# A change to a kernel

A Trainium2 kernel in raw Bass. Each change is traced through the code before it is run; then its result is given, and at the end why.

## The inputs

From the reference program:

~~~python
kernel_name = 'mk_adj_resnorm_d2_adj_r2_5c8205'
~~~

The reference program's inputs, by name, type and shape:

~~~text
x: float32 [2048, 256]
adj: int32 [2048, 2048]
nodemask: int32 [2048]
L0_gnn_h_target: float32 [2048, 256]
L0_gnn_ln1_scale: float32 [256]
L0_gnn_ln1_bias: float32 [256]
L0_gnn_Wq: float32 [256, 256]
L0_gnn_bq: float32 [256]
L0_gnn_Wk: float32 [256, 256]
L0_gnn_bk: float32 [256]
L0_gnn_Wv: float32 [256, 256]
L0_gnn_bv: float32 [256]
L0_gnn_Wo: float32 [256, 256]
L0_gnn_bo: float32 [256]
L0_gnn_ln2_scale: float32 [256]
L0_gnn_ln2_bias: float32 [256]
L0_gnn_W1: float32 [256, 1024]
L0_gnn_W2: float32 [1024, 256]
L1_gnn_W_w: float32 [256, 256]
L1_gnn_W_b: float32 [256]
L1_gnn_a: float32 [64, 1]
~~~

## The kernel

This version passes the check below. Parts that the changes do not touch are left out, as marked.

~~~python
import concourse.bass as bass
from concourse import mybir
from contextlib import ExitStack
P = 128
N = 2048
D = 256
H = 8
HD = D // H
NT = N // P
NC = D // P
FF = 4 * D
NF = FF // P
VW = HD + 1
PAIRS = NT // 2
NU = NT * NT
NV = NU + 6
NS = 2 * H
EPS = 1e-5
NEG = -1e30
EMPTY = -1e29
SLOPE = 0.2
AR = 4
def build(nc, ln1_sc, ln1_bc, bqc_d, Wbc, x, h_target, adj_s, nodemask, ln1_s, ln1_b, Wq, Wk, bk, Wv, bv, Wo, bo,
# ... lines 24 to 26 left out
    ALU, ACT, AX = mybir.AluOpType, mybir.ActivationFunctionType, mybir.AxisListType
    ds = bass.ds
    with ExitStack() as ctx:
        def sb(name, shape, dt=f32):
            return ctx.enter_context(nc.sbuf_tensor(name, shape, dt))
        def pb(name, shape):
            return ctx.enter_context(nc.psum_tensor(name, shape, f32))
        def sem(name):
            return ctx.enter_context(nc.semaphore(name))
        xs = sb("xs", [P, NT, D])
        ht = sb("ht", [P, NT, D])
        krows = sb("krows", [P, NT, D])
        vrows = sb("vrows", [P, NT, H * VW])
# ... lines 40 to 42 left out
        k_dram = [nc.dram_tensor(f"k_dram{l}", (N, D), f32).ap() for l in range(2)]
        v_dram = [nc.dram_tensor(f"v_dram{l}", (N, H * VW), f32).ap() for l in range(2)]
# ... lines 45 to 53 left out
        bkv = sb("bkv", [P, 2 * D])
        s1bc = sb("s1bc", [P, D])
        b1bc = sb("b1bc", [P, D])
        bobc = sb("bobc", [P, D])
        s2bc = sb("s2bc", [P, D])
        b2bc = sb("b2bc", [P, D])
# ... lines 60 to 71 left out
        before = sb("before", [P, P], bf16)
        nhalf = sb("nhalf", [P, 2 * NT])
        ioc = sb("ioc", [P, P], f16)
        ioh = sb("ioh", [P, NU], bf16)
# ... lines 76 to 83 left out
        mv = sb("mv", [P, 2 * NT, 2])
        ve = sb("ve", [P, 2 * NT])
        rstd = sb("rstd", [P, 2 * NT])
        negmean = sb("negmean", [P, 2 * NT])
        shift = sb("shift", [P, 2 * NT])
        ctx, whole = ExitStack(), ctx
        xstats = sb("xstats", [P, 2 * NT, 6])
# ... lines 91 to 104 left out
        t3 = sb("t3", [1, 1])
        xn = [sb(f"xn{r}", [P, 2, D]) for r in range(2)]
        hT = [sb(f"hT{r}", [P, 2, NC, P]) for r in range(2)]
        bhm = sb("bhm", [P, NC, P])
        ctx, group = ExitStack(), ctx
        adjb = [sb(f"adjb{r}", [P, N], i32) for r in range(AR)]
        ctx.close()
        ctx = ExitStack()
# ... lines 113 to 136 left out
        Z = [sb(f"Z{r}", [P, H * P]) for r in range(2)]
        Y = sb("Y", [P, H * P])
        Pr = [sb(f"Pr{r}", [P, H * P]) for r in range(2)]
        PTs = [sb(f"PTs{r}", [P, H * P]) for r in range(2)]
        mu = sb("mu", [P, H])
        old = [sb(f"old{r}", [P, H]) for r in range(2)]
        dm = [sb(f"dm{r}", [P, H]) for r in range(2)]
        ea = [sb(f"ea{r}", [P, H]) for r in range(2)]
        ctx.close()
        ctx = ExitStack()
        e8 = sb("e8", [P, NT, H])
        w8 = sb("w8", [P, NT, H])
        l8 = sb("l8", [P, NT, H])
        ctxr = sb("ctxr", [P, 2, D])
        tmpr = sb("tmpr", [P, 2, D])
        z = sb("z", [P, 2, D])
        y = sb("y", [P, 2, D])
        yx = sb("yx", [P, 2, D])
        ctxT = sb("ctxT", [P, 2, NC, P])
        yT = sb("yT", [P, NC, 2, P])
        h1 = sb("h1", [P, NF, 2 * P])
        x1s = sb("x1s", [P, 2, D])
        x1T = sb("x1T", [P, 2, NC, P])
        qrow = sb("qrow", [P, 2, D])
        ctx.close()
        ctx = whole
        pS = [pb(f"pS{r}", [P, H * P]) for r in range(2)]
        pPT = pb("pPT", [P, H * P])
        pKT = pb("pKT", [P, 512])
        pO = pb("pO", [P, 512])
        ld_x, ld_h, ld_w, ld_small = sem("ld_x"), sem("ld_h"), sem("ld_w"), sem("ld_small")
        ld_late = sem("ld_late")
        adj_ld = [sem(f"adj_ld{r}") for r in range(AR)]
        adj_used, consts, dconsts, waug = sem("adj_used"), sem("consts"), sem("dconsts"), sem("waug")
        ve_ready, rstd_ready = sem("ve_ready"), sem("rstd_ready")
        xn_ready, ht_done = sem("xn_ready"), sem("ht_done")
        tx_ready, hT_ready = sem("tx_ready"), sem("hT_ready")
        kvp_ready, kv_done = sem("kvp_ready"), sem("kv_done")
        qp_ready, q_done = sem("qp_ready"), sem("q_done")
        kv_stored = [sem("kv_stored0"), sem("kv_stored1")]
        any_ready, pos_ready, pay_ready = sem("any_ready"), sem("pos_ready"), sem("pay_ready")
        oh_ready, oh_used, idx_ready = sem("oh_ready"), sem("oh_used"), sem("idx_ready")
        done_ready, rows_ready = sem("done_ready"), sem("rows_ready")
        vm_ready, vm_done = sem("vm_ready"), sem("vm_done")
        phase = sem("phase")
        carrier = sem("carrier")
        out_done = sem("out_done")
        S = []
        for l in range(2):
            S.append({n: sem(f"{n}_{l}") for n in (
                "k_got0", "k_got1", "v_got0", "v_got1", "m_got0", "m_got1", "q_got0", "q_got1",
                "listed", "vlisted", "mask_ready", "kt_ready", "kt_done", "s_ready", "s_free",
                "y_ready", "z_ready", "exp_done", "ea_done", "pt_ready", "pt_done",
                "pv_done", "merged", "q_clear")})
        M = [{n: sem(f"{n}_m{l}") for n in (
            "w8_ready", "ctx_ready", "ctxT_ready", "ctxT_done", "wo_ready", "ve_ready",
            "rstd_ready", "y_ready", "yT_ready", "yT_done", "h1_ready", "h1_done", "ff_ready",
            "yx_ready", "x1_ready", "x1T_ready", "x1T_done", "h_ready", "h_done",
            "qrT_ready", "qT_done", "parts_ready", "c_ready", "relu_done", "exp_ready", "out_ready")} for l in range(2)]
        block = ctx.enter_context(nc.Block())
        def meet(e, k):
            e.drain().then_inc(phase, 1)
            e.wait_ge(phase, 5 * k)
        NORM_PARTS = [(0, 0, NT), (1, NT, NT + NT // 2), (1, NT + NT // 2, 2 * NT)]
        def load4(engine, table, p, top):
            return nc.values_load_multi_w_load_instructions(
                table[0:1, ds(p, 1), :].rearrange("o p f -> o (p f)"), engines=[engine], min_val=0,
                max_val=top)[1]
        def wait_alone(e, semaphore, value):
            e.wait_ge(semaphore, value)
            e.sem_inc(carrier, 1)
        def heads(ap, w):
            return ap.rearrange("p (h w) -> p h w", w=w)
        def values(ap):
            return heads(ap, VW)[:, :, 0:HD]
        def store_rows(g, l, j, n):
            g.dma_start(k_dram[l].rearrange("(p a) w -> p a w", a=NT)[:, ds(j, n), :],
                        krows[:, ds(j, n), :]).then_inc(kv_stored[l], 16)
            g.dma_start(v_dram[l].rearrange("(p a) w -> p a w", a=NT)[:, ds(j, n), :],
                        vrows[:, ds(j, n), :]).then_inc(kv_stored[l], 16)
        def mean_part(j):
            return qT[:, ds(j, 1), :, :].rearrange("p o c t -> p (o c t)")
        SMALL, LATE = 16 * 9, 16 * 13
        def sync_attention(sp, l):
            s = S[l]
            np_ = sp.value_load(npair[0:1, 0:1], min_val=1, max_val=NU // 2)
            def bring(u, r, j):
                sp.wait_ge(s["s_ready"], u + 1)
                for a in range(4):
                    rows = slice(HD * a, HD * a + HD)
                    sp.dma_start(qz[r][rows, a:H:4, :],
                                 qT[rows, ds(j, 1), :, :].rearrange("p o c t -> p (o c) t")
                                 ).then_inc(s[f"q_got{r}"], 16)
            sp.wait_ge(s["q_clear"], 1)
            tiles = load4(mybir.EngineType.SP, tile4, 0, NT - 1)
            bring(0, 0, tiles[2])
            bring(1, 1, tiles[3])
            with sp.Fori(0, np_) as p:
                tiles = load4(mybir.EngineType.SP, tile4, p + 1, NT - 1)
                bring(p * 2 + 2, 0, tiles[2])
                bring(p * 2 + 3, 1, tiles[3])
            for r in range(2):
                wait_alone(sp, s[f"q_got{r}"], (np_ + 1) * 64)
        @block.sync
        def _(sp):
            sp.dma_start(xs[:, :, :], x.rearrange("(p a) d -> p a d", a=NT)).then_inc(ld_x, 16)
            sp.dma_start(ht[:, :, :], h_target.rearrange("(p a) d -> p a d", a=NT)).then_inc(ld_h, 16)
            adj_v = adj_s.rearrange("(p i j) a -> p i (j a)", i=NT, j=NT)
            sp.wait_ge(ld_small, SMALL)
            for r in range(AR):
                sp.dma_start(adjb[r][:, :], adj_v[:, r, :]).then_inc(adj_ld[r], 16)
            with sp.Fori(1, NT // AR) as it:
                for r in range(AR):
                    sp.wait_ge(adj_used, it * AR + (r + 1 - AR))
                    sp.dma_start(adjb[r][:, :], adj_v[:, ds(it * AR + r, 1), :].rearrange(
                        "p i n -> p (i n)")).then_inc(adj_ld[r], 16)
            with sp.Fori(0, NT // AR) as it:
                sp.wait_ge(kv_done, it * AR + (AR + 2))
                store_rows(sp, 0, it * AR, AR)
            sp.wait_ge(kv_stored[0], 32 * NT // AR)
            meet(sp, 1)
            sync_attention(sp, 0)
            meet(sp, 2)
            with sp.Fori(0, PAIRS) as i:
                sp.wait_ge(M[0]["h_done"], i * 2 + 2)
                store_rows(sp, 1, i * 2, 2)
            sp.wait_ge(kv_stored[1], 32 * PAIRS)
            meet(sp, 3)
            sync_attention(sp, 1)
            meet(sp, 4)
            with sp.Fori(0, PAIRS) as i:
                sp.wait_ge(M[1]["out_ready"], i + 1)
                sp.dma_start(out.rearrange("(p a) d -> p a d", a=NT)[:, ds(i * 2, 2), :],
                             krows[:, ds(i * 2, 2), :]).then_inc(out_done, 16)
            sp.wait_ge(out_done, 16 * PAIRS)
        def pool_attention(g, l):
            s = S[l]
            np_ = g.value_load(npair[0:1, 0:1], min_val=1, max_val=NU // 2)
            def sources(u, r, c):
                wait_alone(g, s["mask_ready"], u + 1)
                wait_alone(g, s["kt_ready"], u + 1)
                g.tensor_copy(urow[r][:, 0:1], srow[:, ds(c, 1)])
                g.tensor_copy(uinv[r][:, :], invalid[:, ds(c, 1)])
                g.tensor_copy(urow[r][:, 1:2], mrow[:, ds(c, 1)]).then_inc(s["listed"], 1)
                wait_alone(g, s["listed"], u + 1)
                g.indirect_dma_start(Mg[r][:, :], None, adj_s,
                                     bass.IndirectOffsetOnAxis(ap=urow[r][:, 1:2], axis=0)
                                     ).then_inc(s[f"m_got{r}"], 16)
                g.indirect_dma_start(Kg[r][:, :], None, k_dram[l],
                                     bass.IndirectOffsetOnAxis(ap=urow[r][:, 0:1], axis=0)
                                     ).then_inc(s[f"k_got{r}"], 16)
            def gather_values(r):
                g.indirect_dma_start(Vg[r][:, :], None, v_dram[l],
                                     bass.IndirectOffsetOnAxis(ap=vrow[r][:, 0:1], axis=0)
                                     ).then_inc(s[f"v_got{r}"], 16)
            def source_values(u, r, c):
                wait_alone(g, s["pv_done"], u + 1)
                g.tensor_copy(vrow[r][:, 0:1], srow[:, ds(c, 1)]).then_inc(s["vlisted"], 1)
                wait_alone(g, s["vlisted"], u + 2)
                gather_values(r)
            first = g.value_load(npair[0:1, 3:4], min_val=0, max_val=NU)
            sources(0, 0, first)
            columns = load4(mybir.EngineType.Pool, col4, 0, NU)
            sources(1, 1, columns[0])
            g.memset(PTs[1][:, :], 0.0)
            g.memset(vrow[1][:, :], 0).then_inc(s["vlisted"], 1)
            wait_alone(g, s["vlisted"], 1)
            gather_values(1)
            source_values(0, 0, first)
            sources(2, 0, columns[1])
            third = g.value_load(npair[0:1, 1:2], min_val=0, max_val=NU)
            sources(3, 1, third)
            with g.Fori(0, np_) as p:
                columns = load4(mybir.EngineType.Pool, col4, p, NU)
                sources(p * 2 + 4, 0, columns[2])
                source_values(p * 2 + 1, 1, columns[0])
                sources(p * 2 + 5, 1, columns[3])
                source_values(p * 2 + 2, 0, columns[1])
            for n in ("m_got", "k_got"):
                for r in range(2):
                    wait_alone(g, s[f"{n}{r}"], (np_ + 2) * 16)
            for r in range(2):
                wait_alone(g, s[f"v_got{r}"], (np_ + 1) * 16)
        @block.gpsimd
        def _(g):
            g.memset(identf[:, :], 0.0)
            g.memset(before[:, :], 1.0)
            g.memset(onesm[:, :], 1.0 / N)
            g.memset(ones16[:, :], 1.0)
            g.memset(nhalf[:, :], -0.5)
            g.memset(ablk[:, :, :], 0.0)
            g.iota(ioc[:, :], [[1, P]], base=0, channel_multiplier=0,
                   allow_small_or_imprecise_dtypes=True)
            g.iota(ioh[:, :], [[1, NT], [0, NT]], base=0, channel_multiplier=0,
                   allow_small_or_imprecise_dtypes=True)
            g.iota(iou[:, :], [[1, NV]], base=0, channel_multiplier=0,
                   allow_small_or_imprecise_dtypes=True)
            g.drain()
            g.affine_select(out=identf[:, :], in_=identf[:, :], compare_op=ALU.not_equal, fill=1.0,
                            base=0, pattern=[[-1, P]], channel_multiplier=1)
            g.affine_select(out=before[:, :], in_=before[:, :], compare_op=ALU.is_ge, fill=0.0,
                            base=-1, pattern=[[1, P]], channel_multiplier=-1)
            g.drain().then_inc(consts, 1)
            for i, (_, lo, hi) in enumerate(NORM_PARTS):
                mine = slice(lo, hi)
                g.wait_ge(ve_ready, i + 1)
                g.tensor_tensor(rstd[:, mine], ve[:, mine], nhalf[:, mine], ALU.pow)
                g.drain()
                g.tensor_tensor(shift[:, mine], negmean[:, mine], rstd[:, mine], ALU.mult
                                ).then_inc(rstd_ready, 1)
            g.memset(vrows[:, :, HD:H * VW:VW], 1.0)
            g.iota(idp1[:, :], [[1, NT], [0, NT]], base=1, channel_multiplier=NT,
                   allow_small_or_imprecise_dtypes=True).then_inc(consts, 1)
            g.wait_ge(ld_small, SMALL)
            g.drain().then_inc(ht_done, 2)
            g.tensor_tensor(bobc[:, :], bobc[:, :], b1bc[:, :], ALU.add)
            g.drain()
            with g.Fori(0, NT // AR) as it:
                for k in range(AR):
                    j = it * AR + k
                    row = ht[:, ds(j, 1), :].rearrange("p o d -> p (o d)")
                    g.wait_ge(xn_ready, j + 1)
                    g.tensor_tensor(row, xn[k % 2][:, 1, :], s1bc[:, :], ALU.mult)
                    g.drain().then_inc(ht_done, 1)
                    g.tensor_tensor(row, row, bobc[:, :], ALU.add)
            meet(g, 1)
            pool_attention(g, 0)
            meet(g, 2)
            m = M[0]
            def average(i):
                for k in range(2):
                    mine = Oacc[:, ds(i * 2 + k, 1), :].rearrange("p o w -> p (o w)")
                    g.tensor_tensor(heads(ctxr[:, k, :], HD), values(mine),
                                    w8[:, ds(i * 2 + k, 1), :].rearrange("p o h -> p (o h)")
                                    .unsqueeze(2).broadcast_to([P, H, HD]), ALU.mult)
                    g.tensor_tensor(heads(tmpr[:, k, :], HD), heads(vmean[:, :], HD),
                                    e8[:, ds(i * 2 + k, 1), :].rearrange("p o h -> p (o h)")
                                    .unsqueeze(2).broadcast_to([P, H, HD]), ALU.mult)
                g.drain()
                g.tensor_tensor(ctxr[:, :, :], ctxr[:, :, :], tmpr[:, :, :], ALU.add
                                ).then_inc(m["ctx_ready"], 1)
            def rsqrt(count):
                g.wait_ge(m["ve_ready"], count)
                g.tensor_tensor(rstd[:, 0:2], ve[:, 0:2], nhalf[:, 0:2], ALU.pow
                                ).then_inc(m["rstd_ready"], 1)
            def residual(i):
                g.wait_ge(m["y_ready"], i + 1)
                g.tensor_tensor(yx[:, :, :], y[:, :, :], xs[:, ds(i * 2, 2), :], ALU.add
                                ).then_inc(m["yx_ready"], 1)
            g.wait_ge(m["w8_ready"], 1)
            average(0)
            g.wait_ge(m["ctxT_ready"], 1)
            average(1)
            g.memset(qrow[:, :, :], 0.0)
            g.drain()
            g.memset(qrow[:, :, 1:D:HD], 1.0)
            rsqrt(1)
            g.memset(krows[:, :, :], 0.0)
            g.drain()
            g.memset(krows[:, :, 0:D:HD], 1.0).then_inc(consts, 1)
            residual(0)
            rsqrt(2)
            with g.Fori(1, PAIRS - 1) as i:
                rsqrt(i * 2 + 1)
                average(i + 1)
                residual(i)
                rsqrt(i * 2 + 2)
            rsqrt(PAIRS * 2 - 1)
            residual(PAIRS - 1)
            rsqrt(PAIRS * 2)
            meet(g, 3)
            pool_attention(g, 1)
# ... lines 409 to 411 left out
            def parts(i):
                for k in range(2):
                    j = ds(i * 2 + k, 1)
                    g.tensor_tensor(heads(krows[:, j, :].rearrange("p o d -> p (o d)"), HD),
                                    values(Oacc[:, j, :].rearrange("p o w -> p (o w)")),
                                    w8[:, j, :].rearrange("p o h -> p (o h)").unsqueeze(2)
                                    .broadcast_to([P, H, HD]), ALU.mult)
                    last = g.tensor_tensor(heads(mean_part(i * 2 + k), HD), heads(vmean[:, :], HD),
                                           e8[:, j, :].rearrange("p o h -> p (o h)")
                                           .unsqueeze(2).broadcast_to([P, H, HD]), ALU.mult)
                last.then_inc(m["parts_ready"], 1)
            def norm(i):
                pair = ds(i * 2, 2)
                wait_alone(g, m["ve_ready"], i + 1)
                g.tensor_tensor(rstd[:, pair], ve[:, pair], nhalf[:, 0:2], ALU.pow)
                g.drain()
                g.tensor_tensor(shift[:, pair], negmean[:, pair], rstd[:, pair], ALU.mult
                                ).then_inc(m["rstd_ready"], 1)
            for i in range(4):
                parts(i)
            with g.Fori(0, PAIRS - 4) as i:
                norm(i)
                parts(i + 4)
            for i in range(PAIRS - 4, PAIRS):
                norm(i)
        def bcast(ap):
            return ap.partition_broadcast(P)
        def act_attention(act, l):
# ... lines 440 to 446 left out
            def keys(u, r):
                act.wait_ge(s["kt_ready"], u + 3)
                act.wait_ge(s["s_ready"], u + 1)
                act.activation(KTs[r][:, :], pKT[:, 0:D], ACT.Copy).then_inc(s["kt_done"], 1)
            def slope(u, r):
                act.wait_ge(s["s_ready"], u + 3)
                act.wait_ge(s["s_free"], u + 2)
                act.activation(Y[:, :], pS[r][:, :], ACT.Copy, scale=SLOPE).then_inc(s["y_ready"], 1)
            def weights(u, r):
                act.wait_ge(s["z_ready"], u + 3)
                act.wait_ge(s["pt_ready"], u + 1)
                act.activation(Pr[r][:, :], Z[r][:, :], ACT.Exp).then_inc(s["exp_done"], 1)
                act.activation(ea[r][:, :], dm[r][:, :], ACT.Exp).then_inc(s["ea_done"], 1)
            def transposed(u, r):
                act.wait_ge(s["pt_ready"], u + 3)
                act.wait_ge(s["pv_done"], u + 1)
                act.activation(PTs[r][:, :], pPT[:, :], ACT.Copy).then_inc(s["pt_done"], 1)
# ... lines 464 to 468 left out
            keys(2, 0)
            with act.Fori(0, np_) as p:
                for r in range(2):
                    u = p * 2 + r
# ... lines 473 to 478 left out
        def _(act):
            def small(dst, src):
                act.dma_start(dst, src).then_inc(ld_small, 16)
            def late(dst, src):
                act.dma_start(dst, src).then_inc(ld_late, 16)
            def rows(w):
                return w.rearrange("(c p) n -> p c n", p=P)
            act.dma_start(wkv[:, :, 0:D], rows(Wk)).then_inc(ld_w, 16)
            act.dma_start(wkv[:, :, D:2 * D], rows(Wv)).then_inc(ld_w, 16)
            act.dma_start(wq[:, :, :], rows(Wq)).then_inc(ld_w, 16)
            small(s1c[:, :], ln1_sc)
            small(b1c[:, :], ln1_bc)
# ... lines 491 to 493 left out
            small(bkv[:, D:2 * D], bcast(bv))
            small(s1bc[:, :], bcast(ln1_s))
            small(b1bc[:, :], bcast(ln1_b))
            small(bobc[:, :], bcast(bo))
            late(bhc[:, :], Wbc)
            for q in range(4):
# ... lines 500 to 511 left out
            def normalise(j, r):
                wait_alone(act, tx_ready, j + 1)
                wait_alone(act, ht_done, j + 1)
                for i, src in enumerate((xs, ht)):
                    last = act.activation(xn[r][:, i, :], src[:, ds(j, 1), :].rearrange("p o d -> p (o d)"),
                                          ACT.Identity, bias=shift[:, ds(j + i * NT, 1)],
                                          scale=rstd[:, ds(j + i * NT, 1)])
                last.then_inc(xn_ready, 1)
            def scale(j, r):
                act.wait_ge(tx_ready, j + 3)
                act.wait_ge(qp_ready, j + 1)
                for i in range(2):
                    for c in range(NC):
                        last = act.activation(
                            hT[r][:, i, c, :], pS[r][:, (2 * i + c) * P:(2 * i + c + 1) * P],
                            ACT.Identity, bias=b1c[:, c:c + 1], scale=s1c[:, c:c + 1])
                last.then_inc(hT_ready, 1)
            def queries(j, r):
                act.wait_ge(qp_ready, j + 3)
                for c in range(NC):
                    last = act.activation(
                        qT[:, ds(j, 1), c, :].rearrange("p o t -> p (o t)"),
                        (pKT, pO)[r][:, c * P:(c + 1) * P],
                        ACT.Identity, bias=bqc[:, c:c + 1], scale=float(HD) ** -0.5)
                last.then_inc(q_done, 1)
            act.wait_ge(rstd_ready, 2)
            for r in range(2):
                normalise(r, r)
            act.wait_ge(ld_small, SMALL)
            act.wait_ge(dconsts, 1)
            scale(0, 0)
            normalise(2, 0)
            act.wait_ge(rstd_ready, len(NORM_PARTS))
            def step(j, r):
                scale(j + 1, 1 - r)
                queries(j, r)
            with act.Fori(0, NT // 2 - 2) as it:
                for r in range(2):
                    step(it * 2 + r, r)
                    normalise(it * 2 + (r + 3), 1 - r)
            step(NT - 4, 0)
            normalise(NT - 1, 1)
            step(NT - 3, 1)
            step(NT - 2, 0)
            queries(NT - 1, 1)
            meet(act, 1)
            act_attention(act, 0)
            meet(act, 2)
            m = M[0]
            act.preload_act_table(ACT.Gelu_apprx_tanh)
            def turned(i, src, dst, ready, done):
                act.wait_ge(m[ready], i + 1)
                act.activation(dst, src, ACT.Copy).then_inc(m[done], 1)
            def turned_ctx(i):
                turned(i, pS[0][:, 0:512], ctxT[:, :, :, :].rearrange("p k c t -> p (k c t)"),
                       "ctxT_ready", "ctxT_done")
            def turned_y(i):
                turned(i, pS[1][:, 0:512], yT[:, :, :, :].rearrange("p c k t -> p (c k t)"),
                       "yT_ready", "yT_done")
            def turned_x1(i):
                act.wait_ge(m["x1_ready"], i + 1)
                act.activation(xs[:, ds(i * 2, 2), :], x1s[:, :, :], ACT.Copy)
                turned(i, pKT[:, :], x1T[:, :, :, :].rearrange("p k c t -> p (k c t)"),
                       "x1T_ready", "x1T_done")
            def turned_q(i):
                turned(i, pKT[:, :], qT[:, ds(i * 2, 2), :, :].rearrange("p k c t -> p (k c t)"),
                       "qrT_ready", "qT_done")
            def gelu(i, part=range(NF // 2)):
                for f in part:
                    act.wait_ge(m["h1_ready"], i * (NF // 2) + (f + 1))
                    act.activation(h1[:, 2 * f:2 * f + 2, :].rearrange("p f t -> p (f t)"),
                                   (pS[1][:, 512:1024], pPT[:, 0:512])[f % 2],
                                   ACT.Gelu_apprx_tanh).then_inc(m["h1_done"], 1)
# ... lines 585 to 589 left out
            turned_y(1)
            with act.Fori(1, PAIRS - 1) as i:
                gelu(i, range(NF // 2 - 1))
                turned_x1(i - 1)
# ... lines 594 to 607 left out
            def exponentials(i):
                e = vrows[:, ds(i * 2, 2), 0:D]
                wait_alone(act, m["c_ready"], i + 1)
                act.activation(e, krows[:, ds(i * 2, 2), :], ACT.Relu, scale=-1.0
                               ).then_inc(m["relu_done"], 1)
                wait_alone(act, m["relu_done"], i + 1)
                act.activation(e, e, ACT.Exp, scale=-1.0).then_inc(m["exp_ready"], 1)
            def normalised(i):
                wait_alone(act, m["rstd_ready"], i + 1)
                for k in range(2):
                    j = i * 2 + k
                    last = act.activation(krows[:, ds(j, 1), :], ht[:, ds(j, 1), :], ACT.Identity,
                                          bias=shift[:, ds(j, 1)], scale=rstd[:, ds(j, 1)])
                last.then_inc(m["out_ready"], 1)
            exponentials(0)
            with act.Fori(0, PAIRS - 1) as i:
                exponentials(i + 1)
                normalised(i)
            normalised(PAIRS - 1)
        def vector_attention(v, l):
# ... lines 628 to 641 left out
            def per_tile(a, j):
                return a[:, ds(j, 1), :].rearrange("p o w -> p (o w)")
            def mask(u, r, half):
                v.wait_ge(s[f"m_got{r}"], half * 16 + 16)
                v.wait_ge(s["s_ready"], u + 1)
                v.tensor_scalar(Mb[r][:, :], Mg[r][:, :], 0.0, uinv[r][:, 0:1], ALU.is_equal, ALU.max
                                ).then_inc(s["mask_ready"], 1)
            def leak(u, r):
                v.wait_ge(s["y_ready"], u + 1)
                v.wait_ge(s["exp_done"], u + 1)
                v.tensor_tensor(Z[r][:, :], pS[r][:, :], Y[:, :], ALU.max).then_inc(s["s_free"], 1)
            def add(u, j):
                mine = per_tile(Oacc, j)
                v.wait_ge(s["pv_done"], u + 3)
                v.tensor_tensor(mine, mine, pO[:, 0:H * VW], ALU.add).then_inc(s["merged"], 1)
            def rescale(u, r, j):
                mine = per_tile(Oacc, j)
                v.wait_ge(s["ea_done"], u + 2)
                v.tensor_tensor(heads(mine, VW), heads(mine, VW),
                                ea[r][:, :].unsqueeze(2).broadcast_to([P, H, VW]), ALU.mult)
            def step(p, r, tiles):
                u = p * 2 + r
                scores = Z[r] if l else pS[r]
                v.wait_ge(s["s_free" if l else "s_ready"], u + 3)
                v.tensor_reduce(mu[:, :], heads(scores[:, :], P), AX.X, ALU.max)
                kept = per_tile(macc, tiles[2])
                v.tensor_copy(old[r][:, :], kept)
                v.drain()
                v.tensor_tensor(kept, mu[:, :], old[r][:, :], ALU.max)
                rescale(u - 2, r, tiles[0])
                v.drain()
                v.wait_ge(s["exp_done"], u + 1)
                v.tensor_tensor(dm[r][:, :], old[r][:, :], kept, ALU.subtract)
                v.tensor_tensor(heads(Z[r][:, :], P), heads(scores[:, :], P),
                                kept.unsqueeze(2).broadcast_to([P, H, P]), ALU.subtract
                                ).then_inc(s["z_ready"], 1)
                if r == 1:
                    v.load(ahead, tile4[0:1, ds(p + 1, 1), :].rearrange("o p f -> o (p f)"))
                add(u - 2, tiles[0])
                if l == 1:
                    leak(u + 1, 1 - r)
# ... lines 683 to 687 left out
            v.load(ahead, tile4[0:1, 0, :])
            with v.Fori(0, np_) as p:
                tiles = [v.snap(a, min_val=0, max_val=NT - 1) for a in ahead]
                for r in range(2):
# ... lines 692 to 699 left out
        def averaging_weights(v, ready):
            sums = Oacc[:, :, :].rearrange("p j (h w) -> p j h w", w=VW)[:, :, :, HD]
            v.tensor_scalar(e8[:, :, :], macc[:, :, :], EMPTY, None, ALU.is_lt)
            v.drain()
            v.tensor_tensor(l8[:, :, :], e8[:, :, :], sums, ALU.add)
            v.tensor_scalar(w8[:, :, :], e8[:, :, :], -1.0, 1.0, ALU.mult, ALU.add)
            v.drain()
            v.reciprocal(l8[:, :, :], l8[:, :, :])
            v.drain()
            v.tensor_tensor(w8[:, :, :], w8[:, :, :], l8[:, :, :], ALU.mult).then_inc(ready, 1)
        def statistics(v, rows, ready):
            v.drain()
            for k in range(2):
                v.bn_stats(stats[:, k, :], rows[:, k, :])
            v.drain()
            for k in range(2):
                v.bn_aggr(mv[:, k, :], stats[:, k, :])
            v.drain()
            v.tensor_scalar(ve[:, 0:2], mv[:, 0:2, 1], EPS, None, ALU.add).then_inc(ready, 1)
        def between(v):
            m = M[0]
            def norm2(i, count):
                v.wait_ge(m["wo_ready"], i + 1)
                v.tensor_tensor(z[:, :, :], pS[0][:, 512:1024].rearrange("p (k d) -> p k d", k=2),
                                ht[:, ds(i * 2, 2), :], ALU.add)
                statistics(v, z, m["ve_ready"])
                v.wait_ge(m["rstd_ready"], count)
                for k in range(2):
                    v.tensor_scalar(y[:, k, :], z[:, k, :], mv[:, k, 0:1], rstd[:, k:k + 1],
                                    ALU.subtract, ALU.mult)
                v.drain()
                for k in range(2):
                    v.scalar_tensor_tensor(y[:, k, :], y[:, k, :], tm[:, ds(i * 2 + k, 1)],
                                           s2bc[:, :], ALU.mult, ALU.mult)
                v.drain()
                for k in range(2):
                    v.scalar_tensor_tensor(y[:, k, :], b2bc[:, :], tm[:, ds(i * 2 + k, 1)],
                                           y[:, k, :], ALU.mult, ALU.add)
                v.drain().then_inc(m["y_ready"], 1)
            def norm3(i, count):
                v.wait_ge(m["yx_ready"], i + 1)
                v.wait_ge(m["ff_ready"], i + 1)
                v.tensor_tensor(z[:, :, :], pPT[:, 512:1024].rearrange("p (k d) -> p k d", k=2),
                                yx[:, :, :], ALU.add)
                statistics(v, z, m["ve_ready"])
                v.wait_ge(m["rstd_ready"], count)
                for k in range(2):
                    v.tensor_scalar(x1s[:, k, :], z[:, k, :], mv[:, k, 0:1], rstd[:, k:k + 1],
                                    ALU.subtract, ALU.mult)
                v.drain().then_inc(m["x1_ready"], 1)
            def values_scores(i):
                for k in range(2):
                    v.wait_ge(m["h_ready"], i * 2 + (k + 1))
                    j, h = i * 2 + k, (pO, pS[1])[k]
                    v.tensor_tensor(values(vrows[:, ds(j, 1), :].rearrange("p o d -> p (o d)")),
                                    heads(h[:, 0:D], HD), heads(bh[:, 0:D], HD), ALU.add)
                    v.tensor_tensor(qrow[:, k, 0:D:HD], h[:, D:D + H], bh[:, D:D + H], ALU.add)
                    v.tensor_tensor(krows[:, ds(j, 1), 1:D:HD].rearrange("p o h -> p (o h)"),
                                    h[:, D + H:D + NS], bh[:, D + H:D + NS], ALU.add)
                    v.drain().then_inc(m["h_done"], 1)
# ... lines 760 to 764 left out
            v.wait_ge(consts, 2)
            with v.Fori(1, PAIRS - 1) as i:
                norm3(i - 1, i * 2 + 1)
                values_scores(i - 1)
# ... lines 769 to 775 left out
        def ending(v):
            m = M[1]
            def average(i):
                pair = krows[:, ds(i * 2, 2), :].rearrange("p k d -> p (k d)")
                v.wait_ge(m["parts_ready"], i + 1)
                v.tensor_tensor(pair, pair, qT[:, ds(i * 2, 2), :, :].rearrange("p k c t -> p (k c t)"),
                                ALU.add).then_inc(m["c_ready"], 1)
            def positive(i):
                v.scalar_tensor_tensor(ht[:, ds(i * 2, 2), :], krows[:, ds(i * 2, 2), :], 0.0,
                                       xs[:, ds(i * 2, 2), :], ALU.max, ALU.add)
            def negative(i):
                v.wait_ge(m["exp_ready"], i + 1)
                v.scalar_tensor_tensor(ht[:, ds(i * 2, 2), :], vrows[:, ds(i * 2, 2), 0:D], -1.0,
                                       ht[:, ds(i * 2, 2), :], ALU.add, ALU.add)
            def moments(i):
                for k in range(2):
                    v.bn_stats(stats[:, k, :], ht[:, ds(i * 2 + k, 1), :].rearrange("p o d -> p (o d)"))
            def gather_moments():
                for k in range(2):
                    v.bn_aggr(mv[:, k, :], stats[:, k, :])
            def hand_over(i):
                v.tensor_scalar(negmean[:, ds(i * 2, 2)], mv[:, 0:2, 0], -1.0, None, ALU.mult)
                v.tensor_scalar(ve[:, ds(i * 2, 2)], mv[:, 0:2, 1], EPS, None, ALU.add
                                ).then_inc(m["ve_ready"], 1)
            averaging_weights(v, m["w8_ready"])
            v.drain()
            average(0)
            v.drain()
            positive(0)
            average(1)
            v.drain()
            with v.Fori(0, PAIRS - 2) as i:
                negative(i)
                positive(i + 1)
                v.drain()
                moments(i)
                average(i + 2)
                v.drain()
                gather_moments()
                v.drain()
                hand_over(i)
            negative(PAIRS - 2)
            positive(PAIRS - 1)
            v.drain()
            moments(PAIRS - 2)
            v.drain()
            gather_moments()
            v.drain()
            hand_over(PAIRS - 2)
            negative(PAIRS - 1)
            v.drain()
            moments(PAIRS - 1)
            v.drain()
            gather_moments()
            v.drain()
            hand_over(PAIRS - 1)
        @block.vector
        def _(v):
            for i, lo, hi in NORM_PARTS:
                v.wait_ge((ld_x, ld_h)[i], 16)
                for n in range(lo, hi):
                    v.bn_stats(xstats[:, n, :], (xs, ht)[i][:, n % NT, :])
                v.drain()
                for n in range(lo, hi):
                    v.bn_aggr(mv[:, n, :], xstats[:, n, :])
                v.drain()
                v.tensor_scalar(negmean[:, lo:hi], mv[:, lo:hi, 0], -1.0, None, ALU.mult)
                v.tensor_scalar(ve[:, lo:hi], mv[:, lo:hi, 1], EPS, None, ALU.add
                                ).then_inc(ve_ready, 1)
            v.wait_ge(ld_small, SMALL)
            v.tensor_scalar(tm[:, :], nmi[:, :], 1.0, None, ALU.is_equal)
            v.tensor_scalar(bqc[:, :], bqc[:, :], float(HD) ** -0.5, None, ALU.mult)
            v.wait_ge(consts, 1)
            v.tensor_copy(identb[:, :], identf[:, :])
            v.tensor_scalar(negi[:, :, :], identf[:, :].unsqueeze(1).broadcast_to([P, 4, P]), NEG,
                            None, ALU.mult)
            v.drain().then_inc(dconsts, 1)
            v.drain().then_inc(kv_done, 2)
            with v.Fori(0, NT // AR) as it:
                def edges(j, k):
                    v.wait_ge(adj_ld[k], it * 16 + 16)
                    v.tensor_reduce(anyf[:, ds(j * NT, NT)],
                                    adjb[k][:, :].rearrange("p (j a) -> p j a", a=P), AX.X, ALU.max,
                                    apply_absolute_value=True).then_inc(adj_used, 1)
                def keys_values(j, r):
                    v.wait_ge(kvp_ready, j + 1)
                    kvp = pPT[:, 512 * r:512 * r + 512]
                    v.scalar_tensor_tensor(krows[:, ds(j, 1), :].rearrange("p o d -> p (o d)"),
                                           kvp[:, 0:D], tm[:, ds(j, 1)], bkv[:, 0:D],
                                           ALU.mult, ALU.add)
                    v.scalar_tensor_tensor(values(vrows[:, ds(j, 1), :].rearrange("p o d -> p (o d)")),
                                           heads(kvp[:, D:2 * D], HD), tm[:, ds(j, 1)],
                                           heads(bkv[:, D:2 * D], HD),
                                           ALU.mult, ALU.add).then_inc(kv_done, 1)
                for k in range(AR):
                    edges(it * AR + k, k)
                    keys_values(it * AR + k, k % 2)
            v.drain()
            v.tensor_scalar(any16[:, :], anyf[:, :], 0.0, None, ALU.is_gt).then_inc(any_ready, 1)
            v.wait_ge(ld_late, LATE)
            for c in range(NC):
                for q in range(4):
                    rows = slice(HD * q, HD * q + HD)
                    for i in range(2):
                        h = i * H + 4 * c + q
# ... lines 881 to 885 left out
            v.scalar_tensor_tensor(place[:, :], pS[0][:, 512:512 + NU], 1.0, any16[:, :],
                                   ALU.add, ALU.mult)
            v.drain()
            v.tensor_scalar(placei[:, :], place[:, :], float(P - 1), None, ALU.add)
# ... lines 890 to 896 left out
            for b in range(NT):
                last = v.scalar_tensor_tensor(pay[:, :, b], hif[:, :], float(b + 1), idp1[:, :],
                                              ALU.is_equal, ALU.mult)
            last.then_inc(pay_ready, 1)
            with v.Fori(0, NT // 2) as it:
                for r in range(2):
                    j = it * 2 + r
                    v.wait_ge(oh_used, j + 1)
                    v.tensor_tensor(oneh[r][:, :, :], ioc[:, :].unsqueeze(1).broadcast_to([P, NT, P]),
# ... lines 906 to 915 left out
            v.drain()
            v.tensor_tensor_scan(incl[:, :], tmp16[:, 0, :], nbf[:, :], 0.0, ALU.mult, ALU.add)
            v.drain()
            v.tensor_tensor(tmp16[:, 0, :], incl[:, :], identf[:, 0:NT], ALU.mult)
            v.tensor_tensor(tmp16[:, 1, :], nbf[:, :], identf[:, 0:NT], ALU.mult)
            v.drain()
            v.tensor_reduce(inclq[:, 0:2], tmp16[:, :, :], AX.X, ALU.add)
# ... lines 923 to 935 left out
            v.tensor_copy(srow[:, 1:], srcf[:, :])
            v.scalar_tensor_tensor(mrow[:, 1:], srcf[:, :], float(NT), ioh[:, :], ALU.mult, ALU.add)
            v.wait_ge(rows_ready, 1)
            tile_of, units_before = pKT[0:1, 0:NV], pO[0:1, 0:NV]
            v.scalar_tensor_tensor(t0[:, :], tile_of, float(NT), iou[0:1, :], ALU.mult, ALU.add)
            v.tensor_scalar(t1[:, :], iou[0:1, :], incl[0:1, NT - 1:NT], None, ALU.is_lt)
            v.tensor_scalar(t2[:, :], tile_of, float(NT - 1), None, ALU.min)
# ... lines 943 to 947 left out
            v.drain()
            v.tensor_tensor(ucol[:, :], t0[:, :], t1[:, :], ALU.mult)
            v.tensor_copy(npair[:, 1:2], t3[:, :])
            v.drain()
# ... lines 952 to 974 left out
        def mean_values(pe):
            for j in range(NT):
                last = pe.matmul(heads(pS[0][:, 0:D], HD), onesm[:, :], values(vrows[:, j, :]),
                                 start=(j == 0), stop=(j == NT - 1))
            last.then_inc(vm_ready, 1)
        def tensor_attention(pe, l):
# ... lines 981 to 986 left out
            def keys_there(u, r, half):
                pe.wait_ge(s[f"k_got{r}"], half * 16 + 16)
                pe.wait_ge(s["kt_done"], u + 1)
            def turn_keys(r):
                for c in range(NC):
                    last = pe.transpose(pKT[:, c * P:(c + 1) * P], Kg[r][:, c * P:(c + 1) * P],
                                        identf[:, :])
                last.then_inc(s["kt_ready"], 1)
# ... lines 995 to 1008 left out
            def weights_there(u):
                pe.wait_ge(s["pt_done"], u + 1)
                pe.wait_ge(s["exp_done"], u + 3)
            def turn_weights(r):
                for h in range(H):
                    last = pe.transpose(pPT[:, h * P:(h + 1) * P], Pr[r][:, h * P:(h + 1) * P],
                                        identf[:, :])
                last.then_inc(s["pt_ready"], 1)
            def values_there(u, r, half):
                pe.wait_ge(s["pt_done"], u + 2)
                pe.wait_ge(s[f"v_got{r}"], half * 16 + 16)
                pe.wait_ge(s["merged"], u + 2)
            def weigh(r):
                for h in range(H):
                    last = pe.matmul(pO[:, h * VW:(h + 1) * VW], PTs[r][:, h * P:(h + 1) * P],
                                     Vg[r][:, h * VW:(h + 1) * VW], start=True, stop=True)
                last.then_inc(s["pv_done"], 1)
# ... lines 1026 to 1030 left out
            turn_keys(0)
            with pe.Fori(0, np_) as p:
                for r in range(2):
                    u = p * 2 + r
# ... lines 1035 to 1043 left out
        def dense(pe):
            m = M[0]
            def turn(dst, rows, order, ready):
                for b, (k, c) in enumerate(order):
                    last = pe.transpose(dst[:, b * P:(b + 1) * P], rows[:, k, c * P:(c + 1) * P],
                                        identf[:, :])
                last.then_inc(ready, 1)
            by_tile = [(k, c) for k in range(2) for c in range(NC)]
            by_chunk = [(k, c) for c in range(NC) for k in range(2)]
            def turn_ctx(i):
                pe.wait_ge(m["ctx_ready"], i + 1)
                turn(pS[0], ctxr, by_tile, m["ctxT_ready"])
            def project_out(i):
                pe.wait_ge(m["ctxT_done"], i + 1)
                for k in range(2):
                    for c in range(NC):
                        last = pe.matmul(pS[0][:, 512 + D * k:512 + D * (k + 1)], ctxT[:, k, c, :],
                                         wo[:, c, :], start=(c == 0), stop=(c == NC - 1))
                last.then_inc(m["wo_ready"], 1)
            def turn_y(i):
                pe.wait_ge(m["y_ready"], i + 1)
                turn(pS[1], y, by_chunk, m["yT_ready"])
            def widen(i, part=range(NF)):
                pe.wait_ge(m["yT_done"], i + 1)
                for f in part:
                    if f % 2 == 0 and f >= 4:
                        pe.wait_ge(m["h1_done"], i * (NF // 2) + (f // 2 - 1))
# ... lines 1071 to 1076 left out
                    if f % 2:
                        last.then_inc(m["h1_ready"], 1)
            def narrow(i, part=range(2 * NF)):
                pe.wait_ge(m["h1_done"], i * (NF // 2) + NF // 2)
                for k, f in [(n // NF, n % NF) for n in part]:
                    last = pe.matmul(pPT[:, 512 + D * k:512 + D * (k + 1)],
                                     h1[:, f, k * P:(k + 1) * P], w2[:, f, :],
                                     start=(f == 0), stop=(f == NF - 1))
                if 2 * NF - 1 in part:
                    last.then_inc(m["ff_ready"], 1)
            def turn_x1(i):
                pe.wait_ge(m["x1_ready"], i + 1)
                pe.wait_ge(m["qT_done"], i + 1)
                turn(pKT, x1s, by_tile, m["x1T_ready"])
            def project_values(i):
                pe.wait_ge(m["x1T_done"], i + 1)
                for k in range(2):
                    for c in range(NC):
                        last = pe.matmul((pO, pS[1])[k][:, 0:D + NS], x1T[:, k, c, :], wwT[:, c, :],
                                         start=(c == 0), stop=(c == NC - 1))
                    last.then_inc(m["h_ready"], 1)
            def turn_queries(i):
                pe.wait_ge(m["h_done"], i * 2 + 2)
                turn(pKT, qrow, by_tile, m["qrT_ready"])
            turn_ctx(0)
            project_out(0)
            turn_ctx(1)
            pe.wait_ge(m["ve_ready"], 1)
            project_out(1)
            turn_y(0)
            widen(0)
            narrow(0)
            turn_y(1)
            with pe.Fori(1, PAIRS - 1) as i:
                widen(i, range(NF - 2))
                turn_x1(i - 1)
# ... lines 1113 to 1133 left out
        def _(pe):
            pe.drain().then_inc(tx_ready, 2)
            pe.drain().then_inc(qp_ready, 2)
            pe.wait_ge(consts, 1)
            pe.wait_ge(ld_w, 16 * 3)
            if True:
                def turn(j, r):
                    pe.wait_ge(xn_ready, j + 1)
                    pe.wait_ge(hT_ready, j + 1)
                    for i in range(2):
                        for c in range(NC):
                            last = pe.transpose(pS[r][:, (2 * i + c) * P:(2 * i + c + 1) * P],
                                                xn[r][:, i, c * P:(c + 1) * P], identf[:, :])
                    last.then_inc(tx_ready, 1)
                def project(j, r):
# ... lines 1149 to 1161 left out
                turn(0, 0)
                with pe.Fori(0, NT // 2 - 1) as it:
                    for r in range(2):
                        turn(it * 2 + (r + 1), 1 - r)
                        project(it * 2 + r, r)
                turn(NT - 1, 1)
                project(NT - 2, 0)
# ... lines 1169 to 1175 left out
            for i in range(NT - 1):
                mine = any16[:, NT * i:NT * (i + 1)]
                last = pe.matmul(pS[0][:, 512 + NT * (i + 1):512 + NU].rearrange("p (n j) -> p n j", j=NT),
                                 ones16[:, :], mine.unsqueeze(1).broadcast_to([P, NT - 1 - i, NT]),
                                 start=False, stop=(i == NT - 2), skip_group_check=True)
            for i in range(NT):
# ... lines 1182 to 1218 left out
def kernel(x, adj, nodemask, L0_gnn_h_target, L0_gnn_ln1_scale, L0_gnn_ln1_bias, L0_gnn_Wq,
# ... lines 1220 to 1225 left out
    def by_chunk(a, width):
        return np.asarray(a).reshape(-1, width).T
# ... lines 1228 to 1239 left out
    args = {k: nc.dram_tensor(f"in_{k}", a.shape, mybir.dt.from_np(a.dtype),
                              kind="ExternalInput").ap() for k, a in host.items()}
    args["out"] = nc.dram_tensor("out_0", (N, D), mybir.dt.float32, kind="ExternalOutput").ap()
# ... lines 1243 to 1246 left out
~~~

## The check

Each version is built for the chip and then run in the instruction-level simulator with its race detector on. The run must end, and the outputs must be finite and agree with the reference within bounds. A version can fail by a data race, a semaphore race, a deadlock, NaN or inf, wrong values, a read of memory that it has not written, or a refusal by the build. The simulator fills memory that was never written with NaN and refuses most reads of bytes that still belong to an earlier tile.

## Change 1, to the kernel above

~~~diff
--- before.py
+++ after.py
@@ -197,7 +197,7 @@
         def meet(e, k):
             e.drain().then_inc(phase, 1)
             e.wait_ge(phase, 5 * k)
-        NORM_PARTS = [(0, 0, NT), (1, NT, NT + NT // 2), (1, NT + NT // 2, 2 * NT)]
+        NORM_PARTS = [(0, 0, AR), (1, NT, NT + AR), (0, AR, NT), (1, NT + AR, 2 * NT)]
         def load4(engine, table, p, top):
             return nc.values_load_multi_w_load_instructions(
                 table[0:1, ds(p, 1), :].rearrange("o p f -> o (p f)"), engines=[engine], min_val=0,
@@ -239,8 +239,11 @@
                 wait_alone(sp, s[f"q_got{r}"], (np_ + 1) * 64)
         @block.sync
         def _(sp):
-            sp.dma_start(xs[:, :, :], x.rearrange("(p a) d -> p a d", a=NT)).then_inc(ld_x, 16)
-            sp.dma_start(ht[:, :, :], h_target.rearrange("(p a) d -> p a d", a=NT)).then_inc(ld_h, 16)
+            for lo, hi in ((0, AR), (AR, NT)):
+                sp.dma_start(xs[:, lo:hi, :], x.rearrange("(p a) d -> p a d", a=NT)[:, lo:hi, :]
+                             ).then_inc(ld_x, 16)
+                sp.dma_start(ht[:, lo:hi, :], h_target.rearrange("(p a) d -> p a d", a=NT)[:, lo:hi, :]
+                             ).then_inc(ld_h, 16)
             adj_v = adj_s.rearrange("(p i j) a -> p i (j a)", i=NT, j=NT)
             sp.wait_ge(ld_small, SMALL)
             for r in range(AR):
@@ -337,28 +340,35 @@
             g.affine_select(out=before[:, :], in_=before[:, :], compare_op=ALU.is_ge, fill=0.0,
                             base=-1, pattern=[[1, P]], channel_multiplier=-1)
             g.drain().then_inc(consts, 1)
-            for i, (_, lo, hi) in enumerate(NORM_PARTS):
-                mine = slice(lo, hi)
-                g.wait_ge(ve_ready, i + 1)
-                g.tensor_tensor(rstd[:, mine], ve[:, mine], nhalf[:, mine], ALU.pow)
+            def rsqrt(n):
+                _, lo, hi = NORM_PARTS[n]
+                g.wait_ge(ve_ready, n + 1)
+                g.tensor_tensor(rstd[:, lo:hi], ve[:, lo:hi], nhalf[:, lo:hi], ALU.pow)
                 g.drain()
-                g.tensor_tensor(shift[:, mine], negmean[:, mine], rstd[:, mine], ALU.mult
+                g.tensor_tensor(shift[:, lo:hi], negmean[:, lo:hi], rstd[:, lo:hi], ALU.mult
                                 ).then_inc(rstd_ready, 1)
+            def residual(j, r):
+                row = ht[:, ds(j, 1), :].rearrange("p o d -> p (o d)")
+                g.wait_ge(xn_ready, j + 1)
+                g.tensor_tensor(row, xn[r][:, 1, :], s1bc[:, :], ALU.mult)
+                g.drain().then_inc(ht_done, 1)
+                g.tensor_tensor(row, row, bobc[:, :], ALU.add)
+            rsqrt(0)
+            rsqrt(1)
+            g.drain().then_inc(ht_done, 2)
             g.memset(vrows[:, :, HD:H * VW:VW], 1.0)
             g.iota(idp1[:, :], [[1, NT], [0, NT]], base=1, channel_multiplier=NT,
                    allow_small_or_imprecise_dtypes=True).then_inc(consts, 1)
             g.wait_ge(ld_small, SMALL)
-            g.drain().then_inc(ht_done, 2)
             g.tensor_tensor(bobc[:, :], bobc[:, :], b1bc[:, :], ALU.add)
             g.drain()
-            with g.Fori(0, NT // AR) as it:
-                for k in range(AR):
-                    j = it * AR + k
-                    row = ht[:, ds(j, 1), :].rearrange("p o d -> p (o d)")
-                    g.wait_ge(xn_ready, j + 1)
-                    g.tensor_tensor(row, xn[k % 2][:, 1, :], s1bc[:, :], ALU.mult)
-                    g.drain().then_inc(ht_done, 1)
-                    g.tensor_tensor(row, row, bobc[:, :], ALU.add)
+            for j in range(2):
+                residual(j, j)
+            rsqrt(2)
+            rsqrt(3)
+            with g.Fori(1, NT // 2) as it:
+                for r in range(2):
+                    residual(it * 2 + r, r)
             meet(g, 1)
             pool_attention(g, 0)
             meet(g, 2)
@@ -541,13 +551,13 @@
             act.wait_ge(dconsts, 1)
             scale(0, 0)
             normalise(2, 0)
-            act.wait_ge(rstd_ready, len(NORM_PARTS))
             def step(j, r):
                 scale(j + 1, 1 - r)
                 queries(j, r)
             with act.Fori(0, NT // 2 - 2) as it:
                 for r in range(2):
                     step(it * 2 + r, r)
+                    act.wait_ge(rstd_ready, len(NORM_PARTS))
                     normalise(it * 2 + (r + 3), 1 - r)
             step(NT - 4, 0)
             normalise(NT - 1, 1)
@@ -831,8 +841,8 @@
             hand_over(PAIRS - 1)
         @block.vector
         def _(v):
-            for i, lo, hi in NORM_PARTS:
-                v.wait_ge((ld_x, ld_h)[i], 16)
+            for n, (i, lo, hi) in enumerate(NORM_PARTS):
+                v.wait_ge((ld_x, ld_h)[i], 16 + 16 * (n // 2))
                 for n in range(lo, hi):
                     v.bn_stats(xstats[:, n, :], (xs, ht)[i][:, n % NT, :])
                 v.drain()
~~~

### Trace

1. The hunks in order.
 - `NORM_PARTS`: three parts become four: x columns 0:4, h columns 16:20, x 4:16, h 20:32.
 - sync: each of the `xs` and `ht` loads becomes two DMAs, rows 0:4 and 4:16. Both halves of `xs` increment `ld_x`, and both halves of `ht` increment `ld_h`.
 - gpsimd: the norm loop becomes `rsqrt(n)` (`ve`, `rstd`, `shift`, `negmean`), and the row loop becomes `residual(j, r)` (`ht`, `xn`, `s1bc`, `bobc`). The `ht_done` +2 moves earlier. Parts 2 and 3 come after rows 0 and 1.
 - scalar: the wait for all of `rstd_ready` moves into the loop, before `normalise`.
 - vector: the load wait becomes `16 + 16 * (n // 2)`.

2. Coverage of `NORM_PARTS`. Columns 0:4, 16:20, 4:16 and 20:32 cover 0..31 once each. In the vector code, `(xs, ht)[i][:, n % NT, :]` maps columns 16..19 to rows 0..3 and columns 20..31 to rows 4..15, so shapes and indices agree. The inner `for n in range(lo, hi)` rebinds `n`, but the wait uses `n` before that and `enumerate` sets it again on the next trip. The wait values are 16 (`ld_x`), 16 (`ld_h`), 32 (`ld_x`), 32 (`ld_h`).

3. The loads. The SP queue issues x rows 0:4, h rows 0:4, x rows 4:16 and h rows 4:16. The printed lines hold no wait between them, so all four can be in flight together. Each slice is `[128, rows, 256]` fp32, so 4 KiB per partition for the first half and 12 KiB for the second. The slowest dimension is 128 on both sides.

4. Question: does `ld_x >= 16` mean that rows 0:4 have landed? The Trainium skill's DMA page states that a DMA with 128 partitions runs on 16 engines, each posting +1 when its own share lands, and that completion is not FIFO per issuing engine. It adds that with two DMAs in flight on one semaphore, a wait meant for the first can be filled by early completions of the second. Example: 15 engines finish the first x DMA and one of them also finishes its share of the second, while engine 15 still carries part of rows 0:4. The count is then 15 + 1 = 16.

5. The wait then passes with some partitions of `xs[:, 0:4, :]` not written, and `v.bn_stats(xstats[:, n, :], ...)` reads them for n = 0..3. The increments that can meet the wait come from two different DMAs, and nothing orders the second DMA's increments after the wait. Before the change each semaphore had one DMA, and 16 was its full total.

6. The same holds for `ld_h`: the n = 1 wait asks for 16 while two DMAs together post 32. The n = 2 and n = 3 waits ask for 32, the full totals, and those are sound. Could a later wait save the early read? The only printed wait on `ld_x` before the n = 0 reads is the one of 16, so nothing closes it.

7. Comparison with other shared semaphores. `ld_small` gathers many DMAs, but the printed waits ask for `SMALL`, the whole total; `ld_w` is waited at `16 * 3`. `adj_ld` has one semaphore per slot, and a refill waits for `adj_used`, which the vector engine raises only after its wait on that slot. Each `q_got` group of four is preceded by a wait on `s_ready`. Its consumer is in left-out lines of tensor_attention, so no more is claimed there. Step 4 is a new pattern among the printed loads.

8. Deadlock around the moved lines. Pool: `rsqrt(0)` and `rsqrt(1)` need `ve_ready` 1 and 2, which the vector engine raises from its first two parts. Then `ht_done` becomes 2 and `rstd_ready` is 2. ACT runs `normalise(0, 0)` and `normalise(1, 1)`, needing `ht_done` 1 and 2 and `tx_ready` 1 and 2 (the tensor engine starts it at 2). `xn_ready` reaches 2. Pool waits for `ld_small`, whose printed loads ACT issues earlier, then does `residual(0, 0)` and `residual(1, 1)`, giving `ht_done` 4. Then `rsqrt(2)` and `rsqrt(3)` need `ve_ready` 3 and 4, for which the vector engine waits only on loads. No cycle appears.

9. ACT on the first loop trip: it = 0, r = 0 runs `step(0, 0)`, waits for `rstd_ready` 4, then `normalise(3, 1)`, which needs `ht_done` 4, already given by Pool. A middle trip, it = 3, r = 1, runs `normalise(10, 0)` and needs `ht_done` 11 = 2 + residuals 0..8. The last trip, it = 5, r = 1, runs `normalise(14, 0)`; `normalise(15, 1)` follows the loop, and `rstd_ready` is already 4. Pool's loop makes rows 2..15, so `ht_done` ends at 18 as before.

10. Does the early `normalise(2, 0)` read unfinished scale columns? It uses columns 2 and 18, in parts 0 and 1, covered by `act.wait_ge(rstd_ready, 2)`. Column 3 would also be covered, and columns 4 and 20 follow the wait for 4. Pool's later writes to `rstd` and `shift` cover 4:16 and 20:32, which do not overlap those reads.

11. Does `residual(0)` overwrite `ht` rows still to be read by the statistics? It writes row 0 and `residual(1, 1)` writes row 1, while parts 2 and 3 read `xs` rows 4:16 and `ht` rows 4:16. Rows 0 and 1 were read by part 1 before `ve_ready` 2. For j ≥ 2, Pool has passed `rsqrt(3)`, so all statistics are complete. ACT's own read of row j is ordered by `xn_ready`. That place is closed.

12. Pool's in-place pair of writes keeps `g.drain().then_inc(ht_done, 1)` between them. `bobc` is prepared after `ld_small` and drained before the first residual. The later inner `rsqrt` and `residual` rebind the Python names only after the first uses, so the later calls get the later bodies. The new slices and operands keep the engines and dtypes of the old ones.

13. Weighing: the remaining hunks hold up, but the waits of 16 on `ld_x` and `ld_h` are each shared by two DMAs in flight. The first of these is met at the vector engine's opening wait. The unordered read of `xs` is a consequence of that wait, so a data race is the second candidate. The ambiguity is in the structure and not in one schedule, so a race detector is expected to report a semaphore race, first on `ld_x` and alike on `ld_h`.

Verdict before the run: it fails with a semaphore race (chance of passing: 7 in 100).

### Result

The version failed with a semaphore race.

~~~text
SemaphoreRace: DVE (I-2125) waits for semaphore $100 ld_x >= 16, which can be met by SP (I-52) (incremented it to 16) and also by SP (I-54) (incremented it to 32): on hardware the wait may pass after either.
~~~

## Trying a fix

Step 4 found it: DVE's wait `ld_x >= 16` can be met by I-52, rows 0:4, or by I-54, rows 4:16, whose increment reaches 32. `ld_h` has the same slip. The second loads must be issued after both first counts; SP waits supply that without new semaphores.

~~~diff
--- before.py
+++ after.py
@@ -241,4 +241,7 @@
         def _(sp):
             for lo, hi in ((0, AR), (AR, NT)):
+                if lo:
+                    sp.wait_ge(ld_x, 16)
+                    sp.wait_ge(ld_h, 16)
                 sp.dma_start(xs[:, lo:hi, :], x.rearrange("(p a) d -> p a d", a=NT)[:, lo:hi, :]
                              ).then_inc(ld_x, 16)
~~~

SP issues rows 4:16 only after both first loads have posted all 16, so nothing from a second load can fill the early DVE waits; the waits for 32 count full totals. The first loads depend on no other engine, so SP cannot block there. The remaining risk is a fault hidden in the reordered Pool work, though `ht_done` 4 still puts the ones in `vrows` before the first store. Chance of passing: 90 in 100.

The patched version passed the check.

The pass confirms that the patch cures the fault. It adds more order than needed: the try's "must be issued after both first counts" is too strong, since a semaphore for each part would need no wait, and the second `xs` load does not need `ld_h`. It gives up the overlap of the first and second loads, and holds the `adjb` loads behind both waits. The patched version was not run on a chip.

## Why change 1 failed

The rule comes from the Trainium skill's DMA page: a DMA's engines finish independently, completion is not FIFO per issuing engine, and while two DMAs that share a semaphore are in flight, a wait for one DMA's count can be met by increments of both, so it does not show that either one's data has landed; the full total of the two does. The page reports stale partitions from this pattern on trn2, so a chip could read stale rows here too. Before the change each load was one DMA with its own semaphore, which protected the waits of 16.

The trace in hindsight. The forecast before the first run was right, and step 4 decided it. Step 7 set `q_got` aside because its reader stands in left-out lines. Step 6 named `ld_h` as a second case; the message does not report it, but it has the same form, and the patched version orders its second load too. The failing run settles that the checker refuses the shared `ld_x` wait. The pass supports steps 8 to 12 for the moved lines, which the patched version leaves unchanged, but tests none of them alone. Step 3 no longer describes the patched version: its first two loads can be in flight together, and its last two, but not all four.

To carry over. When one load is split into several DMAs in flight together, check that no wait on their shared semaphore asks for less than the full total. Give each part its own semaphore, wait for the sum, or issue the next part only after a wait for the full count of the one before.
